# Second pass over the edges: some tiles take their query rows by indirect gather, the others by one-hot matmul, with the schedule around them moved

A Trainium2 kernel in raw Bass, reviewed for correctness before it was run.

## The reference

~~~python
import numpy as np
import jax
import jax.numpy as jnp
def _softmax(x, axis=-1):
    return jax.nn.softmax(x, axis=axis)
def _gelu(x):
    return jax.nn.gelu(x, approximate=True)
def _silu(x):
    return jax.nn.silu(x)
def _sigmoid(x):
    return jax.nn.sigmoid(x)
def _layernorm(x, axis=-1, eps=1e-05):
    m = jnp.mean(x, axis=axis, keepdims=True)
    v = jnp.var(x, axis=axis, keepdims=True)
    return (x - m) / jnp.sqrt(v + eps)
def _scatter_add(tgt, idx, src, axis=0):
    return tgt.at[idx].add(src)
def _segment_sum(src, seg, n):
    return jax.ops.segment_sum(src, seg, n)
kernel_name = 'mk_gnn_preln_d2_gnn_r64_13ce04'
def setup_inputs(seed: int=0):
    np.random.seed(seed)
    _w = jnp.asarray
    def _rec_inputs():
        import jax
        import jax.numpy as jnp
        _gk = jax.random.key(seed)
        x = -0.0002117 + 1 * jax.random.normal(jax.random.fold_in(_gk, 1), (50000, 256), jnp.float32)
        src = jax.random.randint(jax.random.fold_in(_gk, 2), (12500,), 0, 50000, jnp.int32)
        dst = jnp.minimum((50000 * jax.random.uniform(jax.random.fold_in(_gk, 3), (12500,)) ** 2.0).astype(jnp.int32), 49999)
        _o = jnp.argsort(dst, stable=True)
        src = src[_o]
        dst = dst[_o]
        edge_attr_64 = -9.77346e-05 + 0.999888 * jax.random.normal(jax.random.fold_in(_gk, 12), (12500, 64), jnp.float32)
        edge_weight = jax.random.uniform(jax.random.fold_in(_gk, 13), (12500,), jnp.float32, 0.0, 1)
        return (x, src, dst, edge_attr_64, edge_weight)
    x, src, dst, edge_attr_64, edge_weight = _rec_inputs()
    def _L0_gnn_setup():
        import jax, jax.numpy as jnp
        import numpy as np
        N_NODES = 100000
        N_EDGES = 50000
        D_IN = 256
        D_OUT = 256
        key = jax.random.key(seed)
        k1, k2, k3, k4, k5 = jax.random.split(key, 5)
        inputs = jax.random.normal(k1, (N_NODES, D_IN), dtype=jnp.float32)
        init_range = np.sqrt(6.0 / (D_IN + D_OUT)).astype(np.float32)
        weight = jax.random.uniform(k2, (D_IN, D_OUT), dtype=jnp.float32, minval=-init_range, maxval=init_range)
        edge_src = jax.random.randint(k3, (N_EDGES,), 0, N_NODES, dtype=jnp.int32)
        edge_dst = jax.random.randint(k4, (N_EDGES,), 0, N_NODES, dtype=jnp.int32)
        edge_vals = jax.random.uniform(k5, (N_EDGES,), dtype=jnp.float32)
        return {'inputs': inputs, 'weight': weight, 'edge_src': edge_src, 'edge_dst': edge_dst, 'edge_vals': edge_vals}
    _L0_gnn_all = _L0_gnn_setup()
    _L0_gnn_in = {k: v for k, v in _L0_gnn_all.items() if k in ('weight',)}
    del _L0_gnn_all
    def _L1_gnn_setup():
        import jax, jax.numpy as jnp
        import numpy as np
        N, E, D, H, FE = (50000, 12500, 256, 8, 64)
        HD = D // H
        key = jax.random.key(seed)
        ks = jax.random.split(key, 14)
        sD = 1.0 / np.sqrt(D)
        sF = 1.0 / np.sqrt(FE)
        return {'h': jax.random.normal(ks[0], (N, D), jnp.float32), 'efeat': jax.random.normal(ks[1], (E, FE), jnp.float32), 'src': jax.random.randint(ks[2], (E,), 0, N), 'dst': jax.random.randint(ks[3], (E,), 0, N), 'Wq': jax.random.normal(ks[4], (D, D), jnp.float32) * sD, 'Wk': jax.random.normal(ks[5], (D, D), jnp.float32) * sD, 'Wv': jax.random.normal(ks[6], (D, D), jnp.float32) * sD, 'W1': jax.random.normal(ks[7], (FE, D), jnp.float32) * sF, 'b1': jnp.zeros((D,), jnp.float32), 'W2': jax.random.normal(ks[8], (D, H), jnp.float32) * sD, 'b2': jnp.zeros((H,), jnp.float32), 'Wo': jax.random.normal(ks[9], (D, D), jnp.float32) * sD, 'bo': jnp.zeros((D,), jnp.float32)}
    _L1_gnn_all = _L1_gnn_setup()
    _L1_gnn_in = {k: v for k, v in _L1_gnn_all.items() if k in ('Wq', 'Wk', 'Wv', 'W1', 'b1', 'W2', 'b2', 'Wo', 'bo')}
    del _L1_gnn_all
    return {'x': x, 'src': src, 'dst': dst, 'edge_attr_64': edge_attr_64, 'edge_weight': edge_weight, 'L0_gnn_weight': _L0_gnn_in['weight'], 'L1_gnn_Wq': _L1_gnn_in['Wq'], 'L1_gnn_Wk': _L1_gnn_in['Wk'], 'L1_gnn_Wv': _L1_gnn_in['Wv'], 'L1_gnn_W1': _L1_gnn_in['W1'], 'L1_gnn_b1': _L1_gnn_in['b1'], 'L1_gnn_W2': _L1_gnn_in['W2'], 'L1_gnn_b2': _L1_gnn_in['b2'], 'L1_gnn_Wo': _L1_gnn_in['Wo'], 'L1_gnn_bo': _L1_gnn_in['bo']}
def reference(x, src, dst, edge_attr_64, edge_weight, L0_gnn_weight, L1_gnn_Wq, L1_gnn_Wk, L1_gnn_Wv, L1_gnn_W1, L1_gnn_b1, L1_gnn_W2, L1_gnn_b2, L1_gnn_Wo, L1_gnn_bo):
    import jax
    import jax.numpy as jnp
    def _L0_gnn_ref(inputs, weight, edge_src, edge_dst, edge_vals):
        import jax, jax.numpy as jnp
        import numpy as np
        N_NODES = 100000
        N_EDGES = 50000
        D_IN = 256
        D_OUT = 256
        x = inputs @ weight
        msgs = edge_vals[:, None] * x[edge_src]
        out = jax.ops.segment_sum(msgs, edge_dst, num_segments=inputs.shape[0])
        return jax.nn.relu(out)
    def _L1_gnn_ref(h, efeat, src, dst, Wq, Wk, Wv, W1, b1, W2, b2, Wo, bo):
        import jax, jax.numpy as jnp
        import numpy as np
        N, E, D, H, FE = (50000, 12500, 256, 8, 64)
        HD = D // H
        n = h.shape[0]
        Q = (h @ Wq).reshape(n, H, HD)
        K = (h @ Wk).reshape(n, H, HD)
        V = (h @ Wv).reshape(n, H, HD)
        score = jnp.einsum('ehd,ehd->eh', Q[dst], K[src]) / np.sqrt(HD)
        score = score + jax.nn.relu(efeat @ W1 + b1) @ W2 + b2
        m = jax.ops.segment_max(score, dst, num_segments=n)
        ex = jnp.exp(score - m[dst])
        denom = jax.ops.segment_sum(ex, dst, num_segments=n)
        alpha = ex / denom[dst]
        out = jax.ops.segment_sum(alpha[:, :, None] * V[src], dst, num_segments=n)
        out = out.reshape(n, D)
        return out @ Wo + bo
    h = jnp.maximum(_layernorm(x, axis=-1), 0.0)
    x = x + _L0_gnn_ref(h, L0_gnn_weight, src, dst, edge_weight)
    h = jnp.maximum(_layernorm(x, axis=-1), 0.0)
    x = x + _L1_gnn_ref(h, edge_attr_64, src, dst, L1_gnn_Wq, L1_gnn_Wk, L1_gnn_Wv, L1_gnn_W1, L1_gnn_b1, L1_gnn_W2, L1_gnn_b2, L1_gnn_Wo, L1_gnn_bo)
    return x
_drawn_inputs = setup_inputs
def setup_inputs(seed=0):
    import zlib
    import numpy as np
    out = dict(_drawn_inputs(seed))
    spreads = {'L1_gnn_b1': (0.0, 2.0), 'L1_gnn_b2': (0.0, 2.0), 'L1_gnn_bo': (0.0, 0.1)}
    factors = {'L1_gnn_Wq': 9.737,
     'L1_gnn_Wk': 10.231,
     'edge_attr_64': 4.441,
     'L1_gnn_W1': 4.408,
     'L1_gnn_W2': 4.428}
    for name, (base, spread) in spreads.items():
        noise = np.random.default_rng([zlib.crc32(name.encode()), seed]).standard_normal(out[name].shape)
        drawn = base * np.exp(spread * noise) if base else spread * noise
        out[name] = jnp.asarray(drawn.astype(out[name].dtype))
    for name, factor in factors.items():
        out[name] = (out[name] * factor).astype(out[name].dtype)
    return out
~~~

## The kernel before

This version passed the check below.

Parts that the change does not touch are left out, as marked.

~~~python
import concourse.bass as bass
import numpy as np
from concourse import mybir
from contextlib import ExitStack
N, E, D, H, FE = 50000, 12500, 256, 8, 64
HD = D // H
P = 128
J = 7
T = -(-E // P)
G = T // J
EP = T * P
GE = J * P
NC = D // P
GH = G * H
EPS = 1e-5
BIG = 1e30
PAD_DST = 65535
SKIP = 1000000.0
BR = 9
IDLE = (10, 4, 16, 5, 12, 3)
NROW = N // P
BULK = NROW // BR
REST = NROW - BULK * BR
TAIL = N - NROW * P
EARLY = G
LAG = J + 4
LAST_Q = T - LAG - 1
MIDDLE = EARLY + 24
PARTS = ((0, 4), (4, J))
EVEN, ODD = (J + 1) // 2, J // 2
HALVES = ((0, EVEN * P), (EVEN * P, GE))
QUARTERS = (0, 2 * P, 4 * P, GE - 2 * P)
def gnn_program(nc, x, dst, src, wgt, eattr, W, Wq, Wk, Wv, W1, b1, W2, b2, Wo, bo, out):
    f32 = mybir.dt.float32
    i32 = mybir.dt.int32
    bf16 = mybir.dt.bfloat16
    u16 = mybir.dt.uint16
    ALU = mybir.AluOpType
    ACT = mybir.ActivationFunctionType
    AX = mybir.AxisListType.X
    x1_d = nc.dram_tensor("x1", (EP, D), f32, kind="Internal").ap()
    h2_d = nc.dram_tensor("h2", (EP, D), f32, kind="Internal").ap()
    q_d = nc.dram_tensor("q", (EP, D), f32, kind="Internal").ap()
    srcf_d = nc.dram_tensor("src_f", (T, P), u16, kind="Internal").ap()
    end_d = nc.dram_tensor("run_end", (EP,), bf16, kind="Internal").ap()
    cont_d = nc.dram_tensor("cont", (EP + 1,), bf16, kind="Internal").ap()
    ctx = ExitStack()
    with ctx:
        def sb(name, shape, dt=f32):
            return ctx.enter_context(nc.sbuf_tensor(name, shape, dt))
        def pb(name, shape, dt=f32):
            return ctx.enter_context(nc.psum_tensor(name, shape, dt))
        def sem(name):
            return ctx.enter_context(nc.semaphore(name))
# ... lines 55 to 79 left out
        key_step = sb("key_step", [T + 1, 2, P + 1], bf16)
        first_k = sb("half_minus_first_dst", [T + 1, 1])
        wcol = sb("w_col", [P, T])
        scol = sb("src_col", [P, T])
        dg_i = sb("dst_gather", [P, T], i32)
        sg_i = sb("src_gather", [P, T], i32)
        out_i = sb("out_scatter", [P, T], i32)
        slot_i = sb("slot_gather", [P, T], i32)
        end_i = sb("run_end_after", [T, 1], i32)
        row_no = sb("row_no", [P, 1])
        sc_all = sb("scores", [P, J, G, H])
        st1 = sb("st1", [P, 2, J, 6])
        st2 = sb("st2", [P, 2, J, 6])
        mv1, mv2 = sb("mv1", [P, 2, J, 2]), sb("mv2", [P, 2, J, 2])
        sd1, rs1, nm1 = (sb(n, [P, 2, J]) for n in ("sd1", "rs1", "nm1"))
        sd2, rs2, nm2 = (sb(n, [P, 2, J]) for n in ("sd2", "rs2", "nm2"))
        pm = sb("pm", [P, J])
        pz = sb("pz", [P, J])
        first_i = sb("first_src", [P, 2 * J], i32)
        ssum = sb("ssum", [P, J * H])
        col = sb("col", [GH, 4])
# ... lines 101 to 136 left out
        def goes_on(u):
            return flags[:, u * P:(u + 1) * P]
        def msg(u):
            return msgs[:, (u % 2) * D:(u % 2 + 1) * D]
        def A(u):
# ... lines 142 to 144 left out
        def C(u):
            return ringC[:, u * D:(u + 1) * D]
        def group(ring, b):
            return ring[:, b * J * D:(b + 1) * J * D].rearrange("p (j d) -> p j d", d=D)
        bank = [pb(f"bank{i}", [P, 512]) for i in range(8)]
# ... lines 150 to 167 left out
        msg_rdy, ag, aT2, w2p, x1r = (sem(n) for n in (
            "message_ready", "messageT_in_psum", "aggT_ready", "l0_in_psum", "x1_ready"))
        t2, hT2, qp, q2 = (sem(n) for n in ("h2T_in_psum", "h2T_ready", "q_in_psum", "q_ready"))
        st_x = [sem2("x1_stored_part0"), sem2("x1_stored_part1")]
        st_h = [sem2("h2_stored_part0"), sem2("h2_stored_part1")]
        st_q = sem2("q_stored_part")
        bulk_bo, bulk_sum = sem("bulk_filled_with_bo"), [sem(f"bulk_x_added_by_load_{i}") for i in range(4)]
        bulk_ld, bulk_st, bulk_add = ([sem(f"bulk_{n}_{i}") for i in range(4)] for n in ("loaded", "stored", "added"))
        t3, hT3, kv, v3, k3 = (sem(n) for n in (
            "hsrcT_in_psum", "hsrcT_ready", "kv_in_psum", "v_stored", "k_used"))
        o_in = [sem(f"h2_overlaid_{i}") for i in range(2 * J)]
        ql, end_in = sem2("q_loaded"), sem2("run_ends_in")
        s_end, end_out, open_in, open_out, open_to = (sem(n) for n in (
            "run_ends_ready", "run_ends_in_dram", "open_q_in", "open_q_in_dram", "open_q_in_ring"))
        same_rdy, qs, qc = (sem(n) for n in ("same_run_ready", "q_spread_in_psum", "q_spread_ready"))
        lag3, s_bo, s_reach = sem("dve_lag3"), sem("bo_parts_step"), sem("reach_of_carries")
        rb_free = sem("masks_in_ringB_used")
        s_flag, x_ps, x_sb, s_sm, pe_sm, act_sm, al_ps, s_al = (sem(n) for n in (
            "flags_in", "scoresT_in_psum", "scoresT_ready", "dve_softmax", "pe_softmax", "act_softmax",
            "alpha_in_psum", "alpha_ready"))
        x4, on4 = sem2("x1_loaded"), sem2("goes_on_in")
        s4a, s4, ag4, aT4, wo, o4 = (sem(n) for n in (
            "odd_weighted_v_ready", "even_weighted_v_ready", "attn_in_psum", "attnT_ready", "wo_in_psum", "out_rows_ready"))
        sc_out = sem("rows_scattered")
        def need(eng, s, value):
            if value > 0:
# ... lines 194 to 218 left out
        def q_bank(t):
            return bank[0 if t > LAST_Q and (t - LAST_Q) % 2 else 4]
        def q_row(l, j):
            return C(j if l == G - 1 else J + j)
        def edge_rows(dram, g):
            return dram.rearrange("(t p) d -> p t d", p=P)[:, g * J:(g + 1) * J, :]
        xb = x[0:NROW * P, :].rearrange("(p n) d -> p (n d)", p=P)
        ob = out[0:NROW * P, :].rearrange("(p n) d -> p (n d)", p=P)
        def units(g):
            k = MIDDLE - EARLY
            return range(EARLY + k * g // G, EARLY + k * (g + 1) // G)
        HAD = [EARLY // 2 + (MIDDLE - EARLY) // 3] * 2 + [(MIDDLE - EARLY) // 3, 0]
        def bulk_at(u):
            if u < EARLY:
                return u % 2, u // 2
            if u < MIDDLE:
                k = u - EARLY
                return k % 3, k // 3 + (EARLY // 2 if k % 3 < 2 else 0)
            i, k = (0, 3, 1, 2)[(u - MIDDLE) % 4], (u - MIDDLE) // 4
            return i, k + HAD[i]
        def bulk_pieces(u, dram_b, dram):
            buf = bulk[bulk_at(u)[0]]
# ... lines 241 to 252 left out
        BULK_STORES = [0] * 4
# ... lines 254 to 257 left out
        def _(sp):
# ... lines 259 to 277 left out
            for m, sbuf in ((W, Wsb[:, :, :]), (Wq, Wqsb[:, :, :]), (Wo, Wosb[:, :, :]),
                            (Wk, Wkv[:, :, 0:D]), (Wv, Wkv[:, :, D:2 * D])):
                sp.dma_start(sbuf, m.rearrange("(c p) n -> p c n", p=P)).then_inc(s_wts, 16)
            sp.wait_ge(s_end, 1)
            sp.dma_start(end_d.rearrange("(t p) -> t p", p=P), w_endh).then_inc(end_out, 16)
            def bulk_load(u):
                i, n = bulk_at(u)
                need(sp, bulk_st[i], 16 * n)
                for piece, rows_in in bulk_pieces(u, xb, x):
                    sp.dma_start(piece, rows_in).then_inc(bulk_ld[i], 16)
            def bulk_store(u):
# ... lines 289 to 291 left out
                else:
                    sp.wait_ge(bulk_sum[i], 16 * (n - HAD[i] + (1 if u < BULK else 2)))
                for piece, rows_out in bulk_pieces(u, ob, out):
                    sp.dma_start(rows_out, piece).then_inc(bulk_st[i], 16)
            def edges(g, h, b, on):
                def rows_out(sem_ready, sem_st, dram, ring, k, part, rb):
                    l, lo, hi = g - k, PARTS[part][0], PARTS[part][1]
                    sp.wait_ge(sem_ready, J * l + hi)
                    sp.dma_start(edge_rows(dram, l)[:, lo:hi, :], group(ring, rb)[:, lo:hi, :]).then_inc(sem_st, 16)
                if on(-1):
                    a, _, ab = behind(-1, g, h, b)
# ... lines 303 to 310 left out
                    need(sp, eT_ps, a - 1)
                    sp.dma_start(ef[ab].rearrange("p (j f) -> p j f", f=FE), edge_rows(eattr, a)).then_inc(ef_in[ab], 16)
                if 0 <= g < EARLY:
                    bulk_load(g)
                if on(1):
                    _, _, lb = behind(1, g, h, b)
                    rows_out(x1r, st_x[1][lb], x1_d, ringB, 1, 1, lb)
                if 0 <= g - 1 < EARLY:
                    bulk_store(g - 1)
                if on(0):
                    rows_out(x1r, st_x[0][b], x1_d, ringB, 0, 0, b)
            turns(edges, ahead=2, behind=3)
            def flags_in(a):
                sp.dma_start(flags[:, (a % 2) * GE:(a % 2 + 1) * GE], cont_d[a * GE:(a + 1) * GE][None, :]
                             .to_broadcast([P, GE])).then_inc(on4[a % 2], 16)
            def ends_in(a):
                sp.dma_start(run_ends[a % 2], end_d[a * GE:(a + 1) * GE][None, :].to_broadcast([P, GE])).then_inc(end_in[a % 2], 16)
            def q_in(a):
                sp.dma_start(group(ringA, a % 2), edge_rows(q_d, a)).then_inc(ql[a % 2], 16)
            sp.wait_ge(keys, T)
            for a in range(2):
                ends_in(a)
            bulk_load(EARLY)
            bulk_load(EARLY + 1)
            sp.wait_ge(h1, T)
            for i in range(2):
                sp.wait_ge(st_q[i], 32)
            for a in range(2):
                q_in(a)
            for a in range(2):
                sp.wait_ge(ql[a], 16)
            sp.wait_ge(open_in, 16)
            sp.dma_start(q_d.rearrange("(t p) d -> t p d", p=P)[:, P - 1, :], q_open).then_inc(open_out, 16)
            sp.wait_ge(open_out, 16)
            sp.dma_start(ringA[P - 1:P, :].rearrange("o (u d) -> o u d", d=D),
                         q_d.rearrange("(t p) d -> p t d", p=P)[P - 1:P, 0:2 * J, :]).then_inc(open_to, 16)
            bulk_load(EARLY + 2)
            sp.wait_ge(x1r, T)
            for i in range(2):
                for part in range(2):
                    sp.wait_ge(st_h[part][i], 16 * (G // 2))
            for k, fl in enumerate((f_cont, f_next)):
                sp.dma_start(fl, cont_d[k:EP + k].rearrange("(g e) -> g e", g=G)[:, None, :]
                             .to_broadcast([G, H, GE])).then_inc(s_flag, 16)
            for a in range(2):
                flags_in(a)
            for g in range(G):
                for u in units(g):
                    bulk_store(u)
                    if EARLY < u < MIDDLE - 2:
                        bulk_load(u + 2)
                if g + 2 < G:
                    sp.wait_ge(same_rdy, g + 1)
                    ends_in(g + 2)
                    sp.wait_ge(qs, J * (g + 1))
                    q_in(g + 2)
            for u in range(MIDDLE, BULK + 1):
                bulk_store(u)
            def attend(g, h, b, on):
                if on(-1):
                    a, ah, ab = behind(-1, g, h, b)
                    if a > 1:
                        need(sp, aT4, J * (a - 1))
                        flags_in(a)
                        need(sp, o4, J * (a - 1))
                        sp.dma_start(group(ringB, ab), edge_rows(x1_d, a)).then_inc(x4[ab], 16)
            turns(attend, ahead=1, behind=0)
        @block.gpsimd
        def _(pool):
            nc.gpsimd.memset(ident[:, :], 0.0).then_inc(s_cst2, 1)
            nc.gpsimd.iota(iota_i, pattern=[[1, P]], base=1, channel_multiplier=0).then_inc(s_cst2, 1)
            nc.gpsimd.iota(pos_i, pattern=[[1, P]], base=0, channel_multiplier=P).then_inc(s_cst2, 1)
# ... lines 383 to 385 left out
            nc.gpsimd.memset(b2c[:, :], 0.0).then_inc(s_cst2, 1)
            pool.wait_ge(s_cst2, 7)
            nc.gpsimd.affine_select(out=ident[:, :], in_=ident[:, :], compare_op=ALU.not_equal, fill=1.0, base=0,
                                    pattern=[[-1, P]], channel_multiplier=1).then_inc(s_cst, 1)
            nc.gpsimd.affine_select(out=diff[:, 0:T], in_=diff[:, 0:T], compare_op=ALU.not_equal, fill=1.0, base=0,
                                    pattern=[[-1, T]], channel_multiplier=1).then_inc(s_cst, 1)
            nc.gpsimd.affine_select(out=diff[:, T:T + 1], in_=diff[:, T:T + 1], compare_op=ALU.not_equal, fill=1.0, base=1 - T,
                                    pattern=[[0, 1]], channel_multiplier=1).then_inc(s_cst, 1)
            pool.wait_ge(s_cst, 3)
            nc.gpsimd.affine_select(out=diff[:, 0:T], in_=diff[:, 0:T], compare_op=ALU.not_equal, fill=-1.0, base=1,
                                    pattern=[[-1, T]], channel_multiplier=1).then_inc(s_cst, 1)
            def fetch(to, table, at, landed, **more):
                pool.indirect_dma_start(to, None, table, bass.IndirectOffsetOnAxis(ap=at, axis=0),
                                        **more).then_inc(landed, 16)
            def edges(g, h, b, on):
                a, ah, ab = behind(-3, g, h, b)
                d = g + 1
                if on(-3) and a < 2:
                    pool.wait_ge(s_first[ab], 16)
                if on(-3) and a == 2:
                    pool.wait_ge(s_pro, 1)
                for j in range(J):
                    if on(-3):
# ... lines 409 to 411 left out
                    if on(-1):
                        if d == 0 and j == 0:
                            pool.wait_ge(s_pro, 1)
                        need(pool, x1r, J * g + j + 1)
                        t = J * d + j
                        fetch(C(j), x, dg_i[:, t:t + 1], xd_in[j])
                    if j == 3 and 0 <= g < EARLY:
                        i, n = bulk_at(g)
                        if g == 0:
                            pool.wait_ge(s_mlp, 144)
                        pool.wait_ge(bulk_ld[i], 16 * (n + 1))
                        add_bo(None, g)
            turns(edges, ahead=3, behind=0)
            for i in range(2):
                for part in range(2):
                    pool.wait_ge(st_h[part][i], 16 * (G // 2))
            for t in range(T):
                if t == 4:
                    for i in range(2):
                        pool.wait_ge(st_q[i], 16 * G)
                    fetch(q_open, q_d, end_i[:, 0:1], open_in)
                need(pool, t3, t - 2 * J + 1)
                u = t % (2 * J)
                fetch(store[:, t * D:(t + 1) * D], h2_d, slot_i[:, t:t + 1], o_in[u],
                      bounds_check=EP - 1, oob_is_err=False)
            for u in range(MIDDLE, BULK + 1):
                pool.wait_ge(bulk_bo, u - MIDDLE + 1)
                for piece, rows_in in bulk_pieces(u, xb, x):
                    pool.dma_start(piece, rows_in, accum_op=ALU.add,
                                   max_dma_last_dim=BR * D * 2).then_inc(bulk_sum[bulk_at(u)[0]], 16)
            for i in range(4):
                pool.wait_ge(bulk_st[i], 16 * BULK_STORES[i])
            for t in range(T):
                pool.wait_ge(o4, t + 1)
                pool.indirect_dma_start(out, bass.IndirectOffsetOnAxis(ap=out_i[:, t:t + 1], axis=0),
                                        store[:, t * D:(t + 1) * D], None,
                                        bounds_check=N - 1, oob_is_err=False).then_inc(sc_out, 16)
            pool.wait_ge(sc_out, 16 * T)
        @block.scalar
        def _(act):
# ... lines 452 to 454 left out
            def edges(g, h, b, on):
# ... lines 456 to 458 left out
                def message(j):
# ... lines 460 to 462 left out
                    need(act, ag, t - 1)
                    act.wait_ge(h1, t + 1)
                    nc.scalar.activation(msg((b * J + j) % 2)[:, None, :], store3[:, t:t + 1, :], ACT.Copy,
                                         scale=wcol[:, t:t + 1]).then_inc(msg_rdy, 1)
                def copy_q(t):
                    l, j = t // J, t % J
                    act.wait_ge(qp, t + 1)
                    for part, (lo, _) in enumerate(PARTS):
                        if j == lo and l < G - 1:
                            need(act, st_q[part], 16 * l)
                    nc.scalar.copy(q_row(l, j), q_bank(t)[:, 0:D]).then_inc(q2, 1)
                def hidden(half, c):
                    lo, hi = HALVES[half]
# ... lines 476 to 479 left out
                def edge_feats():
                    act.wait_ge(eT_ps, g + 1)
                    nc.scalar.copy(eT[:, 0:ODD * P], bank[5][:, 0:ODD * P])
                    nc.scalar.copy(eT[0:FE, ODD * P:EVEN * P], bank[5][0:FE, ODD * P:EVEN * P]).then_inc(eT_sb, 1)
                def bias_copied():
                    act.wait_ge(b_ps, g + 1)
                    need(act, be_ps, g)
                    nc.scalar.activation(biasT, bank[6][:, 0:2 * P], ACT.Identity, bias=b2c[:, :]).then_inc(b_sb, 1)
                def bias_placed(l):
# ... lines 489 to 492 left out
                    nc.scalar.copy(sc_all[:, 1, l, :], halves[:, 2, 0, 0:H])
                    nc.scalar.copy(sc_all[:, 3:6:2, l, :], halves[:, 3, :, 0:H]).then_inc(be_sb, 1)
                def rows_out(ready, landed, dram, ring, l, part, rb):
                    lo, hi = PARTS[part]
                    act.wait_ge(ready, J * l + hi)
                    act.dma_start(edge_rows(dram, l)[:, lo:hi, :], group(ring, rb)[:, lo:hi, :]).then_inc(landed, 16)
                for j in range(J):
                    if j == 0 and on(2):
# ... lines 501 to 510 left out
                    if 0 <= t < T:
                        act.wait_ge(t2, t + 1)
                        need(act, qp, t - 1)
                        nc.scalar.copy(hT[t % 2], bank[3][:, 0:D].rearrange("p (c e) -> p c e", c=NC)).then_inc(hT2, 1)
                    if 0 < t <= T:
                        copy_q(t - 1)
                    if 1 <= j and on(-1):
                        if j == 1:
                            act.wait_ge(ln1, a + 1)
                        for k in range(j - 1, j if j < J - 1 else J):
                            nc.scalar.activation(store3[:, J * a + k:J * a + k + 1, :], A(ab * J + k)[:, None, :], ACT.Relu,
                                                 bias=nm1[:, ab, k:k + 1], scale=rs1[:, ab, k:k + 1]).then_inc(h1, 1)
                    if j == 2 and on(1):
                        act.wait_ge(var2, l + 1)
# ... lines 525 to 547 left out
                        if j == 5:
                            bias_copied()
            turns(edges, ahead=1, behind=3)
            for t in range(T + 1):
                if t < T:
                    act.wait_ge(t3, t + 1)
                    need(act, kv, t - 1)
                    nc.scalar.copy(hT[t % 2], bank[4 + t % 2][:, 0:D].rearrange("p (c e) -> p c e", c=NC)).then_inc(hT3, 1)
                if t > 0:
                    act.wait_ge(qs, t)
                    need(act, k3, t - 2)
                    nc.scalar.copy(msg(t - 1), bank[(t - 1) % 2][:, 0:D]).then_inc(qc, 1)
                    act.wait_ge(kv, t)
                    nc.scalar.copy(store[:, (t - 1) * D:t * D], bank[2 + (t - 1) % 2][:, 0:D]).then_inc(v3, 1)
            def fill(u):
                i, n = bulk_at(u)
                need(act, bulk_st[i], 16 * n)
                k = BR if u < BULK else REST + 1
                nc.scalar.copy(bulk[i][:, 0:k * D].rearrange("p (r d) -> p r d", d=D),
                               bob[:, None, :].to_broadcast([P, k, D])).then_inc(bulk_bo, 1)
            fill(MIDDLE)
            act.wait_ge(lag3, T)
            for u in range(MIDDLE + 1, MIDDLE + 4):
# ... lines 571 to 576 left out
            for a in range(2):
                act.dma_start(group(ringB, a), edge_rows(x1_d, a)).then_inc(x4[a], 16)
            act.wait_ge(al_ps, 5)
            nc.scalar.copy(sc_all[:, 0:4, :, :], bank[4][:, 0:4 * GH].rearrange("p (j g n) -> p j g n", j=4, n=H)).then_inc(s_al, 1)
            act.wait_ge(s_al, 2)
            for t in range(1, T, 2):
# ... lines 583 to 589 left out
        def _(dve):
# ... lines 591 to 619 left out
            nc.vector.tensor_copy(iota1[:, :], iota_i).then_inc(s_key[0], 1)
            dve.wait_ge(s_tr, 5)
            nc.vector.tensor_copy(scol[:, :], bank[5][:, T:2 * T])
            nc.vector.tensor_copy(sg_i[:, :], bank[5][:, T:2 * T])
# ... lines 624 to 632 left out
            nc.vector.tensor_tensor_scan(w_local[:, ::-1], w_eq[:, ::-1], w_pos[:, ::-1], 0.0, ALU.mult, ALU.add)
            nc.vector.tensor_tensor_scan(w_open[:, ::-1], w_eq[:, ::-1], w_eq[:, ::-1], 1.0, ALU.mult, ALU.min).then_inc(s_nxt, 1)
            dve.wait_ge(s_tr, 6)
            pro.link(nc.vector.tensor_copy(line[:, 0:2, 0:T], bank[7][0:1, 0:2 * T].rearrange("o (k t) -> o k t", k=2)))
            ends = line[:, 2, :]
            nc.vector.tensor_tensor_scan(ends[:, 0:T][:, ::-1], line[:, 1, 0:T][:, ::-1],
                                         line[:, 0, 0:T][:, ::-1], 0.0, ALU.mult, ALU.add).then_inc(s_nxt, 1)
            dve.wait_ge(s_tr, 7)
            pro.link(nc.vector.tensor_copy(next_c, bank[7][0:T, 0:1]))
            pro.link(nc.vector.scalar_tensor_tensor(w_last, w_open, next_c, w_local, ALU.mult, ALU.add))
            nc.vector.tensor_copy(end_i[:, :], w_last[:, P - 1:P])
            nc.vector.tensor_scalar(w_endh, w_last, w_base, float(P - 1), ALU.subtract, ALU.min).then_inc(s_end, 1)
            dve.wait_ge(s_mlp, 144)
            dve.wait_ge(s_key[1], 48)
            norm1, norm2, slot = Chain(dve, step1), Chain(dve, step2), Chain(dve, kstep)
            def edges(g, h, b, on):
                a, ah, ab = behind(-1, g, h, b)
                l, lh, lb = behind(1, g, h, b)
                def add_x(g, h, b, j):
                    u = b * J + j
                    if g == 0 and j == 0:
                        dve.wait_ge(end_out, 16)
                    dve.wait_ge(xd_in[j], 16 * (g + 1))
                    for part, (lo, _) in enumerate(PARTS):
# ... lines 657 to 666 left out
                def slots(j):
# ... lines 668 to 671 left out
                    ins = nc.vector.scalar_tensor_tensor(keys_ps(j), keys_ps(j), scol[:, t:t + 1], iota1[:, :],
                                                         ALU.is_equal, ALU.mult, accum_out=pm[:, j:j + 1])
                    if j == J - 1:
                        slot.link(ins)
                        nc.vector.tensor_scalar(pz[:, :], pm[:, :], 0.0, SKIP, ALU.is_equal, ALU.mult)
                        slot.link(nc.vector.scalar_tensor_tensor(pm[:, :], tau_ps, float(P), pm[:, :], ALU.mult, ALU.add))
                        ins = nc.vector.scalar_tensor_tensor(slot_i[:, J * g:J * (g + 1)], pm[:, :], -float(P + 1), pz[:, :],
                                                             ALU.add, ALU.add)
                        slot.end()
                    ins.then_inc(keys_rd, 1)
                for j in range(J):
                    u, t = b * J + j, J * g + j
                    if j == 0 and on(-1):
                        dve.wait_ge(bn1, J * (a + 1))
                        for k in range(J):
                            ins = nc.vector.bn_aggr(mv1[:, ab, k, :], st1[:, ab, k, :])
                        ins.then_inc(var1, 1)
                    if on(0):
                        if j == 0:
                            dve.wait_ge(fl_in[b], 16 * (h + 1))
# ... lines 692 to 699 left out
                    if j == 1 and on(-1):
# ... lines 701 to 704 left out
                        nc.vector.scalar_tensor_tensor(nm1[:, ab, :], mv1[:, ab, :, 0], -1.0, rs1[:, ab, :],
                                                       ALU.mult, ALU.mult).then_inc(ln1, 1)
                    if on(-2):
                        n, nh, nb = behind(-2, g, h, b)
                        if j == 0:
                            need(dve, var1, n - 1)
                        dve.wait_ge(x_in[nb * J + j], 16 * (nh + 1))
                        nc.vector.bn_stats(st1[:, nb, j, :], A(nb * J + j)).then_inc(bn1, 1)
                    if j == 0 and on(1):
# ... lines 714 to 725 left out
                    if j == 3 and on(1):
# ... lines 727 to 730 left out
                        nc.vector.scalar_tensor_tensor(nm2[:, lb, :], mv2[:, lb, :, 0], -1.0, rs2[:, lb, :],
                                                       ALU.mult, ALU.mult).then_inc(ln2, 1)
                    if on(0):
                        slots(j)
            turns(edges, ahead=2, behind=2)
            def add_unit(u):
                i, n = bulk_at(u)
                dve.wait_ge(bulk_ld[i], 16 * (n + (1 if u < BULK else 2)))
                add_bo(dve, u)
            def same_run(a):
                dve.wait_ge(end_in[a % 2], 16 * (a // 2 + 1))
                need(dve, qs, J * (a - 1))
                nc.vector.tensor_scalar(same[a % 2], run_ends[a % 2], row_no[:, :], None, ALU.is_equal).then_inc(same_rdy, 1)
            def split_bo():
                scratch = hid[:, 1, :]
                w_bo, part = scratch[:, 0:D], scratch[:, D:D + P].bitcast(bf16)
                cut = Chain(dve, s_bo)
                cut.start(0)
                cut.link(nc.vector.tensor_copy(part, bob[:, :]))
                nc.vector.tensor_copy(bo_part[0:1, :], part[0:1, :])
                cut.link(nc.vector.tensor_tensor(w_bo, bob[:, :], part, ALU.subtract))
# ... lines 752 to 755 left out
            def pairs(g, h, b, on):
                if g == 1:
                    split_bo()
                if g == 2:
# ... lines 760 to 763 left out
                    nc.vector.tensor_reduce(col[:, 3:4], f_next, AX, ALU.min)
                    nc.vector.tensor_tensor_scan(from_start, f_cont, f_cont, 1.0, ALU.mult, ALU.min).then_inc(s_reach, 1)
                if g == 3:
                    nc.vector.tensor_tensor_scan(to_end[:, ::-1], f_next[:, ::-1], f_next[:, ::-1], 1.0,
                                                 ALU.mult, ALU.min).then_inc(s_reach, 1)
                if g == 4:
                    dve.wait_ge(s_reach, 2)
                    nc.vector.tensor_scalar(neg_start, from_start, -1.0, BIG, ALU.add, ALU.mult)
                    nc.vector.tensor_scalar(neg_end, to_end, -1.0, BIG, ALU.add, ALU.mult)
                if g == 0:
                    same_run(0)
                for j in range(J + 1):
                    if j < J:
                        t = J * g + j
                        dve.wait_ge(kv, t + 1)
                        dve.wait_ge(qc, t + 1)
                        nc.vector.tensor_tensor(prod[:, j, :], bank[6 + t % 2][:, 0:D], msg(t), ALU.mult).then_inc(k3, 1)
                    if j == 3 and g + 1 < G:
                        same_run(g + 1)
                    if j > 0:
                        dve.wait_ge(k3, J * g + j)
                        nc.vector.tensor_reduce(ssum[:, (j - 1) * H:j * H],
                                                prod[:, j - 1, :].rearrange("p (n e) -> p n e", e=HD),
                                                AX, ALU.add).then_inc(lag3, 1)
                    if j in (2, 5) and j // 3 < len(units(g)):
                        add_unit(units(g)[j // 3])
                dve.wait_ge(lag3, J * (g + 1))
                sc = sc_all[:, :, g:g + 1, :]
                nc.vector.scalar_tensor_tensor(sc, ssum[:, :].rearrange("p (j o n) -> p j o n", j=J, o=1),
                                               float(1.0 / np.sqrt(HD)), sc, ALU.mult, ALU.add).then_inc(x_sb, 1)
            turns(pairs, behind=0)
            sm = Chain(dve, s_sm)
# ... lines 796 to 845 left out
            for lo, hi in ((0, 4 * P), (4 * P, GE)):
                sm.link(nc.vector.reciprocal(fwd[:, lo:hi], fwd[:, lo:hi]))
                nc.vector.tensor_tensor(xs[:, lo:hi], ex[:, lo:hi], fwd[:, lo:hi], ALU.mult).then_inc(pe_sm, 1)
            dve.wait_ge(al_ps, 2 * passes[0] + 2)
            nc.vector.memset(aT[1], 0.0)
            nc.vector.tensor_copy(sc_all[:, 4:J, :, :], bank[5][:, 0:3 * GH].rearrange("p (j g n) -> p j g n", j=3, n=H)).then_inc(s_al, 1)
            dve.wait_ge(s_al, 2)
            def attend(g, h, b, on):
                a, ah, ab = behind(-1, g, h, b)
                def weigh(k):
# ... lines 856 to 859 left out
                    nc.vector.tensor_tensor(A(u).rearrange("p (n e) -> p n e", n=H),
                                            store[:, (J * a + k) * D:(J * a + k + 1) * D].rearrange("p (n e) -> p n e", n=H),
                                            al, ALU.mult).then_inc(s4, 1)
                def add_x1(g, h, b, j):
                    u = b * J + j
# ... lines 865 to 888 left out
        def _(pe):
            def mm(o, lhsT, rhs, start=True, stop=True):
                return nc.tensor.matmul(o, lhsT, rhs, start=start, stop=stop)
            pe.wait_ge(s_key[0], 1)
            for k, r in enumerate((w_dstf, w_src, w_r[:, :], w_fin)):
                nc.tensor.transpose(bank[5][:, k * T:(k + 1) * T], r, ident[0:T, 0:T]).then_inc(s_tr, 1)
            mm(bank[6][0:T + 1, 0:P], diff, w_key).then_inc(s_tr, 1)
            pe.wait_ge(s_nxt, 1)
            mm(bank[7][0:1, 0:T], w_local[:, 0:1], ident[0:T, 0:T])
            mm(bank[7][0:1, T:2 * T], w_open[:, 0:1], ident[0:T, 0:T]).then_inc(s_tr, 1)
            pe.wait_ge(s_nxt, 2)
            mm(bank[7][0:T, 0:1], line[:, 2, 1:T + 1], one_row[0:1, 0:1]).then_inc(s_tr, 1)
            pe.wait_ge(pdve, 12)
            pe.wait_ge(s_mlp, 144)
            pe.wait_ge(s_wts, 80)
            def edges(g, h, b, on):
                a, _, ab = behind(-1, g, h, b)
                def queries(t):
                    pe.wait_ge(hT2, t + 1)
                    need(pe, q2, t if t <= LAST_Q + 1 else t - 1)
                    for c in range(NC):
                        ins = mm(q_bank(t)[:, 0:D], hT[t % 2][:, c, :], Wqsb[:, c, :],
                                 start=(c == 0), stop=(c == NC - 1))
                    ins.then_inc(qp, 1)
# ... lines 913 to 920 left out
                def hidden(c):
# ... lines 922 to 924 left out
                    for half, (lo, hi) in enumerate(HALVES):
                        k = slice(half * FE, (half + 1) * FE)
                        mm(bank[6 - half][:, 0:hi - lo], W1sb[k, c * P:(c + 1) * P], eT[k, 0:hi - lo]).then_inc(hid_ps, 1)
                def bias():
                    pe.wait_ge(hid_sb, 4 * g + 4)
# ... lines 930 to 985 left out
            for t in range(T + 1):
                if t < T:
                    u = t % (2 * J)
                    pe.wait_ge(o_in[u], 16 * (t // (2 * J) + 1))
                    need(pe, hT3, t - 1)
                    for c in range(NC):
                        ins = nc.tensor.transpose(bank[4 + t % 2][:, c * P:(c + 1) * P],
                                                  store[:, t * D + c * P:t * D + (c + 1) * P], ident[:, :])
                    ins.then_inc(t3, 1)
                if t > 0:
                    v = t - 1
                    if v % J == 0:
                        pe.wait_ge(same_rdy, v // J + 1)
                        pe.wait_ge(ql[v // J % 2], 16 * (v // J // 2 + 1))
                        pe.wait_ge(open_to, 16)
                    need(pe, qc, v - 1)
                    mm(bank[v % 2][:, 0:D], same[v // J % 2][:, v % J * P:(v % J + 1) * P], A(v % (2 * J))).then_inc(qs, 1)
                    pe.wait_ge(hT3, v + 1)
                    need(pe, k3, v - 1)
                    need(pe, v3, v - 1)
                    for c in range(NC):
                        mm(bank[6 + v % 2][:, 0:D], hT[v % 2][:, c, :], Wkv[:, c, 0:D],
                           start=(c == 0), stop=(c == NC - 1))
                        ins = mm(bank[2 + v % 2][:, 0:D], hT[v % 2][:, c, :], Wkv[:, c, D:2 * D],
                                 start=(c == 0), stop=(c == NC - 1))
                    ins.then_inc(kv, 1)
# ... lines 1012 to 1040 left out
            def attend(g, h, b, on):
                def project(g, b, j):
# ... lines 1043 to 1045 left out
                    for c in range(NC):
                        mm(bank[2 + t % 4][:, 0:D], aT[v % 2][:, c, :], Wosb[:, c, :], start=(c == 0), stop=False)
                    mm(bank[2 + t % 4][:, 0:D], ones[:, :], bo_part[:, :], start=False).then_inc(wo, 1)
                for j in range(J):
                    if on(0):
                        u, t = b * J + j, J * g + j
                        pe.wait_ge(s4a if t % 2 else s4, t // 2 + 1)
                        need(pe, aT4, t - 1)
                        for c in range(NC):
# ... lines 1055 to 1063 left out
def kernel(**inputs):
# ... lines 1065 to 1084 left out
    args = [nc.dram_tensor(k, v.shape, _mybir.dt.from_np(v.dtype), kind="ExternalInput").ap() for k, v in arrays.items()]
    out = nc.dram_tensor("out_x", (N, D), _mybir.dt.float32, kind="ExternalOutput").ap()
# ... lines 1087 to 1090 left out
~~~

## The change

The kernel brings Q[dst] to each edge by multiplying a one-hot "same run" mask with the stored query tile. This version gathers the query rows straight from DRAM by run-end index for the whole first group and for tiles 2 and 5 of every later group. PE, ACT and DVE can then start the second pass before the open-run rows are patched, and they do fewer mask matmuls and copies. The indices come from a transpose of `w_last` in the prologue. Bulk-row units are redistributed, with 12 early ones and 27 in the middle phase.

~~~diff
--- before.py
+++ after.py
@@ -21,12 +21,13 @@
 NROW = N // P
 BULK = NROW // BR
 REST = NROW - BULK * BR
 TAIL = N - NROW * P
-EARLY = G
+EARLY = G - 2
 LAG = J + 4
+GATHERED = (2, 5)
 LAST_Q = T - LAG - 1
-MIDDLE = EARLY + 24
+MIDDLE = EARLY + 27
 PARTS = ((0, 4), (4, J))
 EVEN, ODD = (J + 1) // 2, J // 2
 HALVES = ((0, EVEN * P), (EVEN * P, GE))
 QUARTERS = (0, 2 * P, 4 * P, GE - 2 * P)
@@ -85,8 +86,9 @@
         sg_i = sb("src_gather", [P, T], i32)
         out_i = sb("out_scatter", [P, T], i32)
         slot_i = sb("slot_gather", [P, T], i32)
         end_i = sb("run_end_after", [T, 1], i32)
+        qg_i = sb("q_gather", [P, J + 2 * (G - 1)], i32)
         row_no = sb("row_no", [P, 1])
         sc_all = sb("scores", [P, J, G, H])
         st1 = sb("st1", [P, 2, J, 6])
         st2 = sb("st2", [P, 2, J, 6])
@@ -176,12 +178,13 @@
         t3, hT3, kv, v3, k3 = (sem(n) for n in (
             "hsrcT_in_psum", "hsrcT_ready", "kv_in_psum", "v_stored", "k_used"))
         o_in = [sem(f"h2_overlaid_{i}") for i in range(2 * J)]
         ql, end_in = sem2("q_loaded"), sem2("run_ends_in")
-        s_end, end_out, open_in, open_out, open_to = (sem(n) for n in (
-            "run_ends_ready", "run_ends_in_dram", "open_q_in", "open_q_in_dram", "open_q_in_ring"))
+        s_end, end_out, open_in, open_out = (sem(n) for n in (
+            "run_ends_ready", "run_ends_in_dram", "open_q_in", "open_q_in_dram"))
         same_rdy, qs, qc = (sem(n) for n in ("same_run_ready", "q_spread_in_psum", "q_spread_ready"))
         lag3, s_bo, s_reach = sem("dve_lag3"), sem("bo_parts_step"), sem("reach_of_carries")
+        s_qg = sem("q_gather_ready")
         rb_free = sem("masks_in_ringB_used")
         s_flag, x_ps, x_sb, s_sm, pe_sm, act_sm, al_ps, s_al = (sem(n) for n in (
             "flags_in", "scoresT_in_psum", "scoresT_ready", "dve_softmax", "pe_softmax", "act_softmax",
             "alpha_in_psum", "alpha_ready"))
@@ -226,8 +229,18 @@
         ob = out[0:NROW * P, :].rearrange("(p n) d -> p (n d)", p=P)
         def units(g):
             k = MIDDLE - EARLY
             return range(EARLY + k * g // G, EARLY + k * (g + 1) // G)
+        def spread(t):
+            return t >= J and t % J not in GATHERED
+        def spreads(t):
+            return sum(spread(v) for v in range(t))
+        def spread_tile(n):
+            return [t for t in range(T) if spread(t)][n]
+        def q_at(t):
+            return t - spreads(t)
+        def q_landed(t):
+            return 16 * (T // (2 * J) + t // (2 * J) + 1)
         HAD = [EARLY // 2 + (MIDDLE - EARLY) // 3] * 2 + [(MIDDLE - EARLY) // 3, 0]
         def bulk_at(u):
             if u < EARLY:
                 return u % 2, u // 2
@@ -325,27 +338,26 @@
                              .to_broadcast([P, GE])).then_inc(on4[a % 2], 16)
             def ends_in(a):
                 sp.dma_start(run_ends[a % 2], end_d[a * GE:(a + 1) * GE][None, :].to_broadcast([P, GE])).then_inc(end_in[a % 2], 16)
             def q_in(a):
-                sp.dma_start(group(ringA, a % 2), edge_rows(q_d, a)).then_inc(ql[a % 2], 16)
+                pairs_of = [r[:, 0:J - 1, :].rearrange("p (k s) d -> p k s d", s=3)[:, :, 0:2, :]
+                            for r in (group(ringA, a % 2), edge_rows(q_d, a))]
+                for k in range(2):
+                    sp.dma_start(pairs_of[0][:, k, :, :], pairs_of[1][:, k, :, :]).then_inc(ql[a % 2], 16)
+                sp.dma_start(group(ringA, a % 2)[:, J - 1:J, :], edge_rows(q_d, a)[:, J - 1:J, :]).then_inc(ql[a % 2], 16)
             sp.wait_ge(keys, T)
-            for a in range(2):
+            for a in (1, 2):
                 ends_in(a)
-            bulk_load(EARLY)
-            bulk_load(EARLY + 1)
-            sp.wait_ge(h1, T)
             for i in range(2):
-                sp.wait_ge(st_q[i], 32)
-            for a in range(2):
-                q_in(a)
-            for a in range(2):
-                sp.wait_ge(ql[a], 16)
+                sp.wait_ge(st_q[i], 16 * G)
+            for u in range(EARLY, EARLY + 3):
+                bulk_load(u)
             sp.wait_ge(open_in, 16)
+            for v in range(4):
+                sp.wait_ge(x_in[v], q_landed(v))
             sp.dma_start(q_d.rearrange("(t p) d -> t p d", p=P)[:, P - 1, :], q_open).then_inc(open_out, 16)
             sp.wait_ge(open_out, 16)
-            sp.dma_start(ringA[P - 1:P, :].rearrange("o (u d) -> o u d", d=D),
-                         q_d.rearrange("(t p) d -> p t d", p=P)[P - 1:P, 0:2 * J, :]).then_inc(open_to, 16)
-            bulk_load(EARLY + 2)
+            q_in(1)
             sp.wait_ge(x1r, T)
             for i in range(2):
                 for part in range(2):
                     sp.wait_ge(st_h[part][i], 16 * (G // 2))
@@ -359,11 +371,14 @@
                     bulk_store(u)
                     if EARLY < u < MIDDLE - 2:
                         bulk_load(u + 2)
                 if g + 2 < G:
-                    sp.wait_ge(same_rdy, g + 1)
-                    ends_in(g + 2)
-                    sp.wait_ge(qs, J * (g + 1))
+                    if g >= 1:
+                        sp.wait_ge(same_rdy, g)
+                        ends_in(g + 2)
+                        sp.wait_ge(qs, spreads(J * (g + 1)))
+                    else:
+                        sp.wait_ge(k3, J * (g + 1))
                     q_in(g + 2)
             for u in range(MIDDLE, BULK + 1):
                 bulk_store(u)
             def attend(g, h, b, on):
@@ -424,17 +439,32 @@
             turns(edges, ahead=3, behind=0)
             for i in range(2):
                 for part in range(2):
                     pool.wait_ge(st_h[part][i], 16 * (G // 2))
-            for t in range(T):
-                if t == 4:
-                    for i in range(2):
-                        pool.wait_ge(st_q[i], 16 * G)
-                    fetch(q_open, q_d, end_i[:, 0:1], open_in)
+            def rows_of_h2(t):
                 need(pool, t3, t - 2 * J + 1)
-                u = t % (2 * J)
-                fetch(store[:, t * D:(t + 1) * D], h2_d, slot_i[:, t:t + 1], o_in[u],
+                fetch(store[:, t * D:(t + 1) * D], h2_d, slot_i[:, t:t + 1], o_in[t % (2 * J)],
                       bounds_check=EP - 1, oob_is_err=False)
+            def rows_of_q(t):
+                if not spread(t):
+                    need(pool, k3, t - 2 * J + 1)
+                    fetch(A(t % (2 * J)), q_d, qg_i[:, q_at(t):q_at(t) + 1], x_in[t % (2 * J)])
+            for t in range(4):
+                rows_of_h2(t)
+            for i in range(2):
+                pool.wait_ge(st_q[i], 16 * G)
+            pool.wait_ge(h1, T)
+            pool.wait_ge(s_qg, 1)
+            fetch(q_open, q_d, end_i[:, 0:1], open_in)
+            for t in range(4):
+                rows_of_q(t)
+            for t in range(4, 10):
+                rows_of_h2(t)
+            pool.wait_ge(open_out, 16)
+            for t in range(10, T + 6):
+                rows_of_q(t - 6)
+                if t < T:
+                    rows_of_h2(t)
             for u in range(MIDDLE, BULK + 1):
                 pool.wait_ge(bulk_bo, u - MIDDLE + 1)
                 for piece, rows_in in bulk_pieces(u, xb, x):
                     pool.dma_start(piece, rows_in, accum_op=ALU.add,
@@ -553,11 +583,13 @@
                     act.wait_ge(t3, t + 1)
                     need(act, kv, t - 1)
                     nc.scalar.copy(hT[t % 2], bank[4 + t % 2][:, 0:D].rearrange("p (c e) -> p c e", c=NC)).then_inc(hT3, 1)
                 if t > 0:
-                    act.wait_ge(qs, t)
-                    need(act, k3, t - 2)
-                    nc.scalar.copy(msg(t - 1), bank[(t - 1) % 2][:, 0:D]).then_inc(qc, 1)
+                    if spread(t - 1):
+                        n = spreads(t - 1)
+                        act.wait_ge(qs, n + 1)
+                        need(act, k3, spread_tile(n - 2) + 1 if n > 1 else 0)
+                        nc.scalar.copy(msg(n), bank[n % 2][:, 0:D]).then_inc(qc, 1)
                     act.wait_ge(kv, t)
                     nc.scalar.copy(store[:, (t - 1) * D:t * D], bank[2 + (t - 1) % 2][:, 0:D]).then_inc(v3, 1)
             def fill(u):
                 i, n = bulk_at(u)
@@ -678,8 +710,14 @@
                         ins = nc.vector.scalar_tensor_tensor(slot_i[:, J * g:J * (g + 1)], pm[:, :], -float(P + 1), pz[:, :],
                                                              ALU.add, ALU.add)
                         slot.end()
                     ins.then_inc(keys_rd, 1)
+                if g == -1:
+                    dve.wait_ge(s_tr, 8)
+                    nc.vector.tensor_copy(qg_i[:, 0:J], bank[4][:, 2 * P:2 * P + J])
+                    at = 2 * P + J + GATHERED[0]
+                    nc.vector.tensor_copy(qg_i[:, J:].rearrange("p (g k) -> p g k", k=2),
+                                          bank[4][:, at:at + J * (G - 1)].rearrange("p (g j) -> p g j", j=J)[:, :, 0:4:3]).then_inc(s_qg, 1)
                 for j in range(J):
                     u, t = b * J + j, J * g + j
                     if j == 0 and on(-1):
                         dve.wait_ge(bn1, J * (a + 1))
@@ -737,10 +775,10 @@
                 i, n = bulk_at(u)
                 dve.wait_ge(bulk_ld[i], 16 * (n + (1 if u < BULK else 2)))
                 add_bo(dve, u)
             def same_run(a):
-                dve.wait_ge(end_in[a % 2], 16 * (a // 2 + 1))
-                need(dve, qs, J * (a - 1))
+                dve.wait_ge(end_in[a % 2], 16 * ((a + 1) // 2))
+                need(dve, qs, spreads(J * (a - 1)))
                 nc.vector.tensor_scalar(same[a % 2], run_ends[a % 2], row_no[:, :], None, ALU.is_equal).then_inc(same_rdy, 1)
             def split_bo():
                 scratch = hid[:, 1, :]
                 w_bo, part = scratch[:, 0:D], scratch[:, D:D + P].bitcast(bf16)
@@ -769,16 +807,19 @@
                 if g == 4:
                     dve.wait_ge(s_reach, 2)
                     nc.vector.tensor_scalar(neg_start, from_start, -1.0, BIG, ALU.add, ALU.mult)
                     nc.vector.tensor_scalar(neg_end, to_end, -1.0, BIG, ALU.add, ALU.mult)
-                if g == 0:
-                    same_run(0)
                 for j in range(J + 1):
                     if j < J:
                         t = J * g + j
                         dve.wait_ge(kv, t + 1)
-                        dve.wait_ge(qc, t + 1)
-                        nc.vector.tensor_tensor(prod[:, j, :], bank[6 + t % 2][:, 0:D], msg(t), ALU.mult).then_inc(k3, 1)
+                        if spread(t):
+                            q_rows = msg(spreads(t))
+                            dve.wait_ge(qc, spreads(t) + 1)
+                        else:
+                            q_rows = A(t % (2 * J))
+                            dve.wait_ge(x_in[t % (2 * J)], q_landed(t))
+                        nc.vector.tensor_tensor(prod[:, j, :], bank[6 + t % 2][:, 0:D], q_rows, ALU.mult).then_inc(k3, 1)
                     if j == 3 and g + 1 < G:
                         same_run(g + 1)
                     if j > 0:
                         dve.wait_ge(k3, J * g + j)
@@ -897,8 +938,10 @@
             mm(bank[7][0:1, 0:T], w_local[:, 0:1], ident[0:T, 0:T])
             mm(bank[7][0:1, T:2 * T], w_open[:, 0:1], ident[0:T, 0:T]).then_inc(s_tr, 1)
             pe.wait_ge(s_nxt, 2)
             mm(bank[7][0:T, 0:1], line[:, 2, 1:T + 1], one_row[0:1, 0:1]).then_inc(s_tr, 1)
+            pe.wait_ge(s_end, 1)
+            nc.tensor.transpose(bank[4][:, 2 * P:2 * P + T], w_last, ident[0:T, 0:T]).then_inc(s_tr, 1)
             pe.wait_ge(pdve, 12)
             pe.wait_ge(s_mlp, 144)
             pe.wait_ge(s_wts, 80)
             def edges(g, h, b, on):
@@ -993,14 +1036,15 @@
                                                   store[:, t * D + c * P:t * D + (c + 1) * P], ident[:, :])
                     ins.then_inc(t3, 1)
                 if t > 0:
                     v = t - 1
-                    if v % J == 0:
-                        pe.wait_ge(same_rdy, v // J + 1)
-                        pe.wait_ge(ql[v // J % 2], 16 * (v // J // 2 + 1))
-                        pe.wait_ge(open_to, 16)
-                    need(pe, qc, v - 1)
-                    mm(bank[v % 2][:, 0:D], same[v // J % 2][:, v % J * P:(v % J + 1) * P], A(v % (2 * J))).then_inc(qs, 1)
+                    if spread(v):
+                        a, n = v // J, spreads(v)
+                        if v == J * a:
+                            pe.wait_ge(same_rdy, a)
+                            pe.wait_ge(ql[a % 2], 48 * ((a + 1) // 2))
+                        need(pe, qc, n - 1)
+                        mm(bank[n % 2][:, 0:D], same[a % 2][:, v % J * P:(v % J + 1) * P], A(v % (2 * J))).then_inc(qs, 1)
                     pe.wait_ge(hT3, v + 1)
                     need(pe, k3, v - 1)
                     need(pe, v3, v - 1)
                     for c in range(NC):
~~~

## The check

The check is the build for the chip, then a run in the instruction-level simulator with its race detector on. The run must end, and the outputs must be finite and agree with the reference within bounds. The ways it can end:

A. it passes
B. a data race: two accesses to the same memory (SBUF, PSUM or DRAM) that nothing orders, a PSUM bank conflict among them
C. a semaphore race: a wait that different increments can meet, or an increment or clear that is not ordered with a wait and can change what the wait sees
D. deadlock or hang: instructions wait on each other for ever, whether the build finds the cycle, the simulator stops, or the run times out
E. NaN or inf turns up in an output or on the way
F. wrong values: finite, but they differ from the reference by more than the check allows
G. a read of memory that was never written or still holds another tile's data, or an access out of bounds
H. the build refuses the kernel: no space, an operand or instruction that the hardware rules do not allow, or a check of the builder such as low-precision accumulation
I. the chip stops the program with an error

## The review, before the run

Constants: T=98, J=7, G=14, BULK=43, EARLY=12, MIDDLE=39.

**Index table.** There are 7+26=33 gathered tiles, and `qg_i` has `J + 2 * (G - 1)` = 33 columns. `q_at(9)`=7, `q_at(12)`=8 and `q_at(16)`=9, which matches the (g, k) order of the second copy. That copy's slice runs over columns 265 to 355, but `0:4:3` touches nothing beyond 352, and the transpose wrote 256 to 353. The new transpose is the eighth `s_tr` increment and DVE waits for 8. No other PE prologue instruction writes bank 4. Its first visible later writer, `queries(0)`, depends on DVE work done after the copy.

**Source of the indices.** PE is a new reader of `w_last`, which is a scratch view. DVE waits on `s_tr` 8 at g == -1, before `ln1` and before `add_x`. DVE's own overwrite and ACT's relu therefore come later. The existing `end_out` wait in `add_x` suggests that the scratch lies in ringB.

**Values.** `w_last` is the global run end. Closed runs previously chose that same row, and open runs took `q_d[end_i]`, which is the same row again. The arithmetic is unchanged.

**q_d.** Pool waits for `16 * G` on both `st_q` before any gather. Gathers 0 to 3 must land (`sp.wait_ge(x_in[v], q_landed(v))`) before SP patches row P-1. Later gathers follow `pool.wait_ge(open_out, 16)`. `q_in(1)` also follows the patch, so dropping the `open_to` copy is sound.

**ringA.** Pool waits `h1` T. SP inherits that through `open_in`.
- `q_in` writes only j = 0,1 / 3,4 / 6, in three DMAs, so the gathered slots 2, 5, 9 and 12 are never overlapped.
- A gather for t waits `k3` ≥ t-13, the exact consumption of tile t-14.
- `q_in(2)` waits `k3` ≥ 7, and later ones wait `qs` ≥ `spreads(J * (g + 1))`.

**Counts.**
- `x_in` stands at 112 after the first pass, and `q_landed` starts at 128. Slots 2, 5, 9 and 12 receive a gather every 14 tiles, so `t // (2 * J) + 1` is right.
- `ql` takes 48 per group. Odd groups reach 336 and even groups 288, matching `48 * ((a + 1) // 2)`.
- `end_in` begins with groups 1 and 2, and `16 * ((a + 1) // 2)` matches.
- `same_rdy` now equals a after `same_run(a)`, and both SP and PE use that numbering.
- `msg(n)` and `bank[n % 2]` are guarded by `spread_tile(n - 2) + 1` and by `qc` ≥ n-1.

**PSUM without the old open wait.** Key/value matmuls for tiles 0 to 6 now start earlier. They still follow `o_in` (all h2 stored, hence the DVE edge work is over) and `hT3` (the ACT edge work is over). The first spread matmul follows `ql[1]`, hence all `st_q`, which covers the late query copies from bank 0.

**Progress.** Pool's `rows_of_q(t - 6)` needs `k3` ≥ t-19, whose h2 and q rows were issued earlier. SP's stores for group g need only DVE pairs(g). `q_in(g + 2)` and `ends_in(g + 2)` need only work already enabled. No cycle found.

**Bulk units.** 27 is divisible by 3, and HAD = [15, 15, 9, 0] matches the actual stores. Group 0 has one unit and the rest have two, so the DVE slots at j = 2, 5 suffice. Unit 43 lands in buffer 0 with n=16 and waits 48, which is right. The omitted later fills must be written in terms of `MIDDLE` and `BULK`.

**Least trusted place.** `q_open` appears to be a view of another buffer whose definition is omitted. `bulk_load(EARLY + 2)` formerly followed `open_out` and now precedes `open_in`. DVE may also write `prod` rows 0 to 3 before `open_out`. If `q_open` overlapped bulk[2] or those rows, that would be a race. The deliberate `16 * G` wait on `st_q` before the loads fits bulk[2] lying over ringC with only that dependency, and nothing shown places `q_open` inside it. The other unknown is SBUF space for 132 more bytes per partition. The semaphore total is unchanged: `open_to` is gone and `s_qg` is added.

Chances: A 77, B 9, C 2, D 4, E 1, F 2, G 1, H 3, I 1.

Forecast: A

## The result

The version passed the check. It also gave the right result on a Trainium2 chip.

## Which parts matter

Each of these was run through the same check:

- the change without its part at lines 557 to 682 (from `act.wait_ge(qs, t)`) of the kernel before: deadlocked ("DeadlockException: Deadlock detected! / simulate(): machine quiescent with 8 timeline(s) still parked — deadlock: /   core 0 I-10642: parked on SemWait { wait: SyncWait { sync_type: semaphore, id: 201, ant_name: Some("hsrcT_ready"), wait_mode: sem_ge_imm, wait_value: Some(3), wait_reg: None }, receive_overhead_ns: 12 }")

## Why

**Query copies on ACT.** Only spread tiles go through PE's mask matmul now. `spread(t)` is false for tiles 0 to 6 and for places 2 and 5 of each later group, so the first `qs` increment belongs to tile 7. The new ACT code waits for `qs` only `if spread(t - 1)`, with the spread-tile number `n` in place of the tile number.

The run with lines 557 to 682 left out shows what that buys. By code order, with the old ACT text:
- ACT, trip t=0, makes `hT3` 1. Trip t=1 makes it 2 and then stands at `act.wait_ge(qs, t)` with value 1. The third increment of `hT3` is in trip t=2, after that wait.
- PE passes v=0 and v=1. In trip t=3 (v=2) it reaches `pe.wait_ge(hT3, v + 1)`, value 3. Its first `qs` increment is at v=7, trip t=8, after that wait.

PE waits for ACT's third `hT3`, and ACT waits for PE's first `qs`. The parked wait on "hsrcT_ready" with value 3 is the one counted out here.

By the hunk headers, the omitted range also takes away the DVE copies into `qg_i` and their `s_qg` increment. Pool would then stop at `pool.wait_ge(s_qg, 1)`, and DVE would stop at its first `x_in` wait for 128. With the new ACT code, PE's v=2 would pass `hT3` 3 and stop at `need(pe, k3, v - 1)`. The printed value therefore points to the ACT half. Neither half was run alone.

**Gathers into ringA.** Pool writes `A(t % (2 * J))`, and DVE reads it after `dve.wait_ge(x_in[t % (2 * J)], q_landed(t))`. Each `x_in` already holds 7 × 16 = 112 from the first pass, so the first gathered tile waits for 128. Without the `T // (2 * J)` term the wait would be met by old loads (not run). Slot reuse is held by `need(pool, k3, t - 2 * J + 1)`, which is the use of tile t-14.

**Group loads beside them.** `q_in` writes only places 0, 1, 3, 4 and 6 of its half, in three DMAs, so it does not overwrite a later group's gathered places. Each group adds 48 to `ql`, and PE waits `48 * ((a + 1) // 2)`. A count left at 16 would be met when one transfer's worth had arrived (not run). Group 2 reuses the half that held group 0's gathers, and `sp.wait_ge(k3, J * (g + 1))` at g=0 holds it back. Later groups use `spreads(J * (g + 1))`.

**The patch of q_d.** SP waits for `open_in` and for gathers 0 to 3 before it writes row P-1. Pool waits for `open_out` before gather 4, and `q_in(1)` comes after the same wait. Every read of `q_d` in the second pass thus lies on one side of the patch.

**Masks.** `ends_in` starts with groups 1 and 2, and both `end_in` and `same_rdy` are counted without group 0. `same[1]` is refilled for group 3 only after `qs` reaches 5, the five spread tiles of group 1.

**Not settled.** The definitions of `q_open`, `w_last` and the other scratch views are left out. The pass shows that the moved `bulk_load` and the new transpose of `w_last` raised no race, but the text does not show why.

## On a chip

The version also gave the right result on a Trainium2 chip, so for this kernel the chip question is answered as far as that statement goes. It does not say how often or with which inputs it ran; the PSUM page of the Trainium skill says colliding reads can come back wrong near the edge of the overlap even without an error, which a single good result does not exclude by itself.

## The review in hindsight

The forecast was right. It was decided by working the counts out: 112 then 128 on `x_in`, 48 per group on `ql`, the shifted numbering of `same_rdy` and `end_in`, and the finding that the gathered slots "are never overlapped". All of these follow from the printed lines, the 112 by way of DVE's first-pass wait on `x_in`, since the loads that raise it are left out.

There is one gap. The paragraph on progress traces Pool and SP and concludes "No cycle found", but it never walks ACT's loop against PE's, where `qs` and `hT3` run in opposite directions. The run with the ACT edit (and the DVE copies into `qg_i`) left out deadlocks with a wait on `hT3` for 3. The line that closes this suspicion is `if spread(t - 1):` around the `qs` wait. The review mentions the guards of `msg(n)` but not that this condition keeps the two engines moving.

The least trusted place, `q_open` under the earlier `bulk_load`, was a fair choice given the lines left out, and the review said that nothing shown placed it there.

## What to carry to other kernels

When a change makes a producer skip some trips, recount every wait on its semaphore in the consumers, and place each wait in code order against the increments that the producer itself needs. Here an ACT loop that kept one `qs` wait per tile stood in front of the third `hT3`, while PE's first `qs` lay behind a wait for it. In a deadlock message, use the awaited value to find the trip: it can tell two possible blocks apart when the omitted part holds both.
